# A change to a kernel

A Trainium2 kernel in raw Bass. Each change is traced through the code before it is run; then its result is given, and at the end why.

## The inputs

From the reference program:

~~~python
kernel_name = 'mk_macaron_d1_jaxref_r8_71a774'
~~~

The reference program's inputs, by name, type and shape:

~~~text
L0_attn_x: float32 [2, 2048, 256]
L0_attn_conv_w: float32 [3, 256, 192]
L0_attn_conv_b: float32 [192]
L0_attn_wq: float32 [64, 8, 64]
L0_attn_bq: float32 [8, 64]
L0_attn_wk: float32 [64, 8, 64]
L0_attn_bk: float32 [8, 64]
L0_attn_wv: float32 [64, 8, 64]
L0_attn_bv: float32 [8, 64]
L0_attn_wo: float32 [8, 64, 64]
L0_attn_bo: float32 [64]
L0_attn_proj_w: float32 [64, 256]
L0_attn_proj_b: float32 [256]
L0_ffn_gate_up_proj: float32 [8, 352, 256]
L0_ffn_down_proj: float32 [8, 256, 176]
L0_ffn_router_w: float32 [8, 256]
~~~

## The kernel

This version passes the check below. Parts that the changes do not touch are left out, as marked.

~~~python
from contextlib import ExitStack
import numpy as np
import concourse.bass as bass
from concourse import mybir
ALU = mybir.AluOpType
ACT = mybir.ActivationFunctionType
AX = mybir.AxisListType
F32 = mybir.dt.float32
F32R = mybir.dt.float32r
BF16 = mybir.dt.bfloat16
I32 = mybir.dt.int32
P = 128
BATCH, SEQ, D = 2, 2048, 256
TOKENS = BATCH * SEQ
TILES = TOKENS // P
DC = D // P
E, TOPK = 8, 2
H = 176
GU = 2 * H
HW = H // 2
HC = ((0, HW), (HW, HW))
EW = DC * GU + 2 * D
SLOT_TILES = (TOPK * TOKENS + E * (P - 1)) // P
SLOT_TILES += SLOT_TILES % 2
TAPS, W = 3, 64
NH, KD = 8, 64
SCALE = float(KD) ** -0.5
V_AT = TAPS * 2 * W
HEAD_AT = [4 * (h % 2) + h // 2 for h in range(NH)]
PRE, POST = 5, 3
GROUP = 8
GROUPS = TILES // GROUP
BATCHED = 4
EPS = 1e-5
MAGIC = 12582912.0
RSQRT_SEED = float(0x5F3759DF)
MASKED = -1e9
class Overlay:
    def __init__(self, tensor):
        self.tensor, self.at = tensor, 0
    def take(self, rows, n, width):
        first, self.at = self.at, self.at + n * width
        return self.tensor[0:rows, first:self.at].rearrange("p (n w) -> p n w", w=width)
class Steps:
    def __init__(self, eng, sem, gate=None):
        self.eng, self.sem, self.gate, self.n, self.loop = eng, sem, gate, 0, 0
    def did(self, instruction):
        instruction.then_inc(self.sem, 1)
        self.n += 1
    def wait(self):
        self.eng.wait_ge(self.sem, self.loop + self.n)
        if self.gate:
            self.eng.sem_inc(self.gate, 1)
    def enter(self, var, per_round):
        self.n0, self.per_round = self.n, per_round
        self.loop = var * per_round
    def leave(self, rounds):
        assert self.n == self.n0 + self.per_round, (self.n - self.n0, self.per_round)
        self.n, self.loop = self.n0 + rounds * self.per_round, 0
NEWTON = 1 + 3 * 4
def newton(eng, st, va, g, t):
    st.did(eng.tensor_scalar(g.bitcast(I32), va.bitcast(I32), -0.5, RSQRT_SEED, ALU.mult, ALU.add))
    st.wait()
    for _ in range(3):
        st.did(eng.tensor_tensor(t, g, g, ALU.mult))
        st.wait()
        st.did(eng.tensor_tensor(t, t, va, ALU.mult))
        st.wait()
        st.did(eng.tensor_scalar(t, t, -0.5, 1.5, ALU.mult, ALU.add))
        st.wait()
        st.did(eng.tensor_tensor(g, g, t, ALU.mult))
        st.wait()
def macaron_kernel(nc, x, conv_w, conv_b, wq, wk, wvT, wo, bq, bk, bo, proj_w, proj_b, gupT, dpT, rwT,
                   out, h_dram, y_dram):
    ctx = ExitStack()
    with ctx:
        def sb(name, shape, dt=F32):
            return ctx.enter_context(nc.sbuf_tensor(name, shape, dt))
        def pb(name, banks):
            return ctx.enter_context(nc.psum_tensor(name, [P, 512 * banks], F32))
        def sem(name):
            return ctx.enter_context(nc.semaphore(name))
# ... lines 83 to 86 left out
        rw_sb = sb("rw_sb", [P, DC * E])
# ... lines 88 to 95 left out
        proj_sb = sb("proj_sb", [W + 1, D])
# ... lines 97 to 111 left out
        rstd = sb("rstd", [P, GROUP])
        nt = sb("nt", [P, GROUP])
        shared = sb("shared", [P, 3584])
        hT_sb = sb("hT_sb", [P, 2, D])
        lg = sb("lg", [P, TILES, E])
# ... lines 117 to 143 left out
        RING = 4
        PAIRS = 4
        stage = sb("stage", [P, 2, RING], I32)
# ... lines 147 to 150 left out
        gate = in_experts.take(P, 2, H)
# ... lines 152 to 162 left out
        ha = in_attention.take(P, 2, D)
        xT = sb("xT", [P, 2, DC, P + TAPS - 1])
        qk = sb("qk", [W + 1, 2, P])
        vtap = sb("vtap", [W, P])
# ... lines 167 to 169 left out
        nmax = sb("nmax", [P, 2, NH])
        psums = sb("psums", [P, 2, NH])
        prec = sb("prec", [P, 2, NH])
        mhaT = sb("mhaT", [W + 1, P])
        hr = sb("hr", [P, 2, D])
        mv4 = sb("mv4", [P, 4, 2])
        var4 = sb("var4", [P, 4])
        nt4 = sb("nt4", [P, 4])
        rstd4 = sb("rstd4", [P, 4])
        shift4 = sb("shift4", [P, 4])
        A = pb("A", 1)
        B = pb("B", 1)
        CC = pb("CC", 2)
        F = pb("F", 1)
        SS = pb("SS", 2)
        G = pb("G", 1)
        loaded = sem("loaded")
        made = sem("made")
        const = sem("const")
# ... lines 189 to 193 left out
        low = sem("low")
        first = {n: sem(f"first_{n}") for n in "normed transposed copied stored".split()}
        last = {n: sem(f"last_{n}") for n in "g0 g1 g2 g3 combined gate".split()}
        x_in = [sem(f"x_in{g}") for g in range(GROUPS)]
        R = [dict() for _ in range(2)]
        for L in range(2):
            for n in ("logits", "picked", "diff", "expd", "counted", "tiles", "lanes", "numbered", "tabled", "table", "gate_pool",
                      "staged", "g0", "g1", "g2", "g3", "rowsT", "rowsT_hi", "rowsT_lo", "gu", "silu",
                      "hid", "hidT", "hidT_hi", "hidT_lo",
                      "y", "y_sb", "st0", "st1", "st2", "st3"):
                R[L][n] = sem(f"r{L}_{n}")
        T = {n: sem(f"a_{n}") for n in (
            "g0", "g1", "gate", "stage", "combined", "moments", "rstd", "normed", "xT", "hrT", "xT_sb",
            "hrT_sb", "halo", "conv", "qkv", "qh", "kh", "vh", "qh_sb", "kh_sb", "vo",
            "scores", "max", "exp", "rec", "norm", "prT", "prT_even", "prT_odd", "mha", "mhaT", "out", "logits", "res",
            "lg", "routed", "stored0", "stored1")}
        written = sem("written")
        rw_in = sem("rw_in")
        final = sem("final")
        passed_dve = sem("passed_dve")
        passed_pool = sem("passed_pool")
        ENGINES = 5
        block = ctx.enter_context(nc.Block())
# ... lines 217 to 219 left out
        w_view = w_lo[:, :].rearrange("p (e n) -> p e n", n=EW)
        loads = [(w_view[:, :, 0:DC * GU], gupT)]
        loads += [(w_view[0:HW, :, DC * GU + c * D:DC * GU + (c + 1) * D], dpT[o:o + w, :, :])
                  for c, (o, w) in enumerate(HC)]
        loads += [(conv_sb[:, :, :], conv_w), (convb_sb[:, 0:1], conv_b[0:2 * W, :]),
                  (convb_sb[W:2 * W, 1:2], conv_b[2 * W:3 * W, :]), (wqk_sb[0:W, 0, :], wq), (wqk_sb[W:W + 1, 0, :], bq),
                  (wqk_sb[0:W, 1, :], wk), (wqk_sb[W:W + 1, 1, :], bk), (wvT_sb[:, :, :], wvT),
                  (wo_sb[:, :, :], wo), (bo_sb[:, :], bo), (proj_sb[0:W, :], proj_w), (proj_sb[W:W + 1, :], proj_b)]
        N_CONST = 10 + BATCH + 4
        def weight_parts():
            for e in range(E):
                for rows_of, cols in ((P, slice(e * EW, e * EW + DC * GU)), (HW, slice(e * EW + DC * GU, (e + 1) * EW))):
                    yield w_lo[0:rows_of, cols], w_hi[0:rows_of, cols], w_lo[0:rows_of, cols].bitcast(F32R)
        def x_tile(t):
            return x_sb[:, bass.ds(t * D, D)]
        def after(eng, sem, n):
            if not isinstance(n, int) or n > 0:
                eng.wait_ge(sem, n)
        FIRST_TURN, LOOP_FROM, LOOP_TO, LAST_TURN = -PRE - 1, 4, TILES - PRE - 1, TILES + POST
        def turns(eng, turn, chain=None, per=0):
            for i in range(FIRST_TURN, LOOP_FROM):
                turn(i, i % 2)
            with eng.Fori(0, (LOOP_TO - LOOP_FROM) // 2) as j:
                if chain:
                    chain.enter(j, per)
                for u in range(2):
                    turn(LOOP_FROM + 2 * j + u, u)
            if chain:
                chain.leave((LOOP_TO - LOOP_FROM) // 2)
            for i in range(LOOP_TO, LAST_TURN):
                turn(i, i % 2)
        ROUNDS = (SLOT_TILES - 4) // RING
        def expert_steps(eng, step):
            for s in range(2):
                step(s, s, 0)
            with eng.Fori(0, ROUNDS) as j:
                for u in range(2, 2 + RING):
                    step(u, RING * j + u, j)
            for s in range(RING * ROUNDS + 2, SLOT_TILES + 2):
                step(s, s, 0)
        def is_tile(s):
            return not isinstance(s, int) or 0 <= s < SLOT_TILES
        def there(b):
            return not isinstance(b, int) or 0 <= b < TILES
        def upto(n):
            return min(n, TILES) if isinstance(n, int) else n
        def end_phase(eng, k):
            eng.drain().then_inc(phase, 1)
            eng.wait_ge(phase, ENGINES * (k + 1))
        @block.sync
        def _(sp):
            for g in range(GROUPS):
                sp.dma_start(x_view[:, g * GROUP:(g + 1) * GROUP, :], x_rows[:, g * GROUP:(g + 1) * GROUP, :]
                             ).then_inc(x_in[g], 16)
                if g == 0:
                    sp.dma_start(rw_sb[:, :], rwT).then_inc(rw_in, 16)
                    for dst, src in loads:
                        sp.dma_start(dst, src).then_inc(loaded, 16)
            def store_first():
                with sp.Fori(0, GROUPS) as g:
                    sp.wait_ge(first["normed"], GROUP * (g + 1))
                    sp.dma_start(h_dram[bass.ds(g * GROUP * P, GROUP * P), :].rearrange("(i p) d -> p i d", p=P),
                                 h_ring[:, :, :]).then_inc(first["stored"], 16)
                sp.wait_ge(first["stored"], 16 * GROUPS)
            def store_second():
                with sp.Fori(0, TILES // 2) as j:
                    for q in range(2):
                        sp.wait_ge(T["routed"], 2 * j + q + 1)
                        sp.dma_start(h_dram[bass.ds((2 * j + q) * P, P), :], hr[:, 1 - q, :]
                                     ).then_inc(T[f"stored{1 - q}"], 16)
                for q in range(2):
                    sp.wait_ge(T[f"stored{q}"], 16 * TILES // 2)
            def store_y(L):
                r = R[L]
                for u in range(RING):
                    sp.sem_inc(r[f"st{u}"], 16)
                with sp.Fori(0, SLOT_TILES // RING) as j:
                    for u in range(RING):
                        sp.wait_ge(r["y_sb"], RING * j + u + 1 + 2)
                        sp.dma_start(y_dram[bass.ds((RING * j + u) * P, P), :], y_sb[:, u, :]
                                     ).then_inc(r[f"st{u}"], 16)
                for u in range(RING):
                    sp.wait_ge(r[f"st{u}"], 16 * (SLOT_TILES // RING + 1))
            store_first()
            end_phase(sp, 0)
            end_phase(sp, 1)
            store_y(0)
            end_phase(sp, 2)
            store_second()
            end_phase(sp, 3)
            end_phase(sp, 4)
            store_y(1)
            end_phase(sp, 5)
            with sp.Fori(0, TILES // PAIRS) as g:
                sp.wait_ge(final, PAIRS * (g + 1))
                sp.dma_start(out_rows[:, bass.ds(g * PAIRS, PAIRS), :], x_view[:, bass.ds(g * PAIRS, PAIRS), :]
                             ).then_inc(written, 16)
            sp.wait_ge(written, 16 * (TILES // PAIRS))
        @block.gpsimd
        def _(pool):
            made_n = [0]
            def const_step(ins):
                ins.then_inc(made, 1)
                made_n[0] += 1
                pool.wait_ge(made, made_n[0])
# ... lines 325 to 347 left out
            def low_parts():
                for n, (whole, hi, lo) in enumerate(weight_parts()):
                    pool.wait_ge(high, n + 1)
                    pool.tensor_tensor(lo, whole, hi.bitcast(F32), ALU.subtract).then_inc(low, 1)
            def numbers(L):
                r = R[L]
                with pool.Fori(0, TILES // BATCHED // 2) as j:
                    for p in range(2):
                        pool.wait_ge(r["tiles"], 2 * j + p + 1)
                        for k in range(TOPK):
                            ins = pool.tensor_tensor(
                                tile_oh[:, p, k, :, :], tile_oh[:, p, k, :, :],
                                number[:, bass.ds((2 * j + p) * BATCHED, BATCHED)].unsqueeze(2)
                                .to_broadcast([P, BATCHED, SLOT_TILES]), ALU.mult)
                        ins.then_inc(r["numbered"], 1)
            def gather_rows(L):
                r = R[L]
                half = 2 * RING
                with pool.Fori(0, SLOT_TILES // half) as j:
                    for k in range(2):
                        pool.wait_ge(r["rowsT"], (2 * j + k) * RING + 1)
                        ids = tok_i[:, bass.ds((2 * j + k) * RING, RING)]
                        pool.tensor_copy(stage[:, k, :], ids).then_inc(r["staged"], 1)
                        pool.wait_ge(r["staged"], 2 * j + k + 1)
                        for u in range(RING):
# ... lines 373 to 378 left out
            def gather_pairs(L, z):
                r = R[L]
                with pool.Fori(0, TILES // PAIRS) as j:
                    for p in range(PAIRS):
                        pool.wait_ge(z["combined"], PAIRS * j + p + 1)
                        pool.tensor_copy(cstage[:, p, :], slot_i[:, :, bass.ds(PAIRS * j + p, 1)]
                                         .rearrange("p k a -> p (k a)")).then_inc(r["staged"], 1)
                        pool.wait_ge(r["staged"], SLOT_TILES // RING + PAIRS * j + p + 1)
                        pool.sem_inc(z["gate"], 1)
                        for k in range(TOPK):
                            pool.indirect_dma_start(
                                out=yg[:, p, k, :], out_offset=None, in_=y_dram[:, :],
                                in_offset=bass.IndirectOffsetOnAxis(ap=cstage[:, p, k:k + 1], axis=0)
                            ).then_inc(z[f"g{p}"], 16)
            def attention():
                t = T
                def turn(i, u):
                    if there(i):
                        pool.wait_ge(t["rec"], i + 1)
                        pool.tensor_tensor(pr[:, u, :, :], pr[:, u, :, :],
                                           prec[:, u, :].unsqueeze(2).to_broadcast([P, NH, P]),
                                           ALU.mult).then_inc(t["norm"], 1)
                    b, q = i + PRE + 1, (u + PRE + 1) % 2
                    if there(b):
                        after(pool, t["combined"], b - 1)
                        pool.tensor_copy(cstage[:, q, :], slot_i[:, :, bass.ds(b, 1)].rearrange("p k a -> p (k a)")
                                         ).then_inc(t["stage"], 1)
                        pool.wait_ge(t["stage"], b + 1)
                        pool.sem_inc(t["gate"], 1)
                        for k in range(TOPK):
                            pool.indirect_dma_start(
                                out=yg[:, q, k, :], out_offset=None, in_=y_dram[:, :],
                                in_offset=bass.IndirectOffsetOnAxis(ap=cstage[:, q, k:k + 1], axis=0)
                            ).then_inc(t[f"g{q}"], 16)
                    if u == 1:
                        pool.wait_ge(t["moments"], i - FIRST_TURN + 1)
                        after(pool, t["normed"], upto(i + 4))
                        after(pool, t["routed"], upto(i - 2))
                        pool.sem_inc(passed_pool, 1)
                        steps.did(pool.tensor_scalar(var4[:, :], mv4[:, :, 1], EPS, None, ALU.add))
                        steps.wait()
                        newton(pool, steps, var4[:, :], rstd4[:, :], nt4[:, :])
                        steps.did(pool.tensor_tensor(shift4[:, :], mv4[:, :, 0], rstd4[:, :], ALU.mult))
                        steps.wait()
                        steps.did(pool.tensor_scalar(shift4[:, :], shift4[:, :], -1.0, None, ALU.mult))
                        steps.wait()
                        pool.sem_inc(t["rstd"], 2)
                steps = Steps(pool, pool_steps, passed_pool)
                turns(pool, turn, steps, 3 + NEWTON)
            end_phase(pool, 0)
            low_parts()
            numbers(0)
            end_phase(pool, 1)
            gather_rows(0)
            end_phase(pool, 2)
            attention()
# ... lines 435 to 441 left out
        def _(a):
            def experts(r):
                a.sem_inc(r["rowsT_hi"], 2)
                a.sem_inc(r["hidT_hi"], 2)
                a.sem_inc(r["y_sb"], 2)
                def silu_s(p, s):
                    a.wait_ge(r["gu"], s + 1 + 2)
                    a.wait_ge(r["hid"], s + 1)
                    a.activation(gate[:, p, :], CC[:, 512 * p:512 * p + H], ACT.Silu).then_inc(r["silu"], 1)
                def rows_high(p, s):
                    a.wait_ge(r["rowsT"], s + 1 + RING)
                    a.wait_ge(r["gu"], s + 1)
                    a.activation(rowsT_hi[:, p, :], (A, B)[p][:, 0:D], ACT.Copy).then_inc(r["rowsT_hi"], 1)
                def hid_high(p, s):
                    a.wait_ge(r["hidT"], s + 1 + 2)
                    a.wait_ge(r["y"], s + 1)
                    a.activation(hidT_hi[:, p, :], (F, G)[p][0:HW, 0:2 * P], ACT.Copy).then_inc(r["hidT_hi"], 1)
                def y_s(u, s, round_):
                    a.wait_ge(r["y"], s + 1 + 2)
                    a.wait_ge(r[f"st{u % RING}"], 16 * (round_ + 1))
                    a.activation(y_sb[:, u % RING, :], SS[:, 512 * (u % 2):512 * (u % 2) + D], ACT.Copy
                                 ).then_inc(r["y_sb"], 1)
                a.preload_act_table(ACT.Silu)
                rows_high(0, 0)
                def step(u, s, j):
                    if is_tile(s + 1):
                        rows_high((u + 1) % 2, s + 1)
                    if is_tile(s):
                        silu_s(u % 2, s)
                    if is_tile(s - 1):
                        hid_high((u - 1) % 2, s - 1)
                    if is_tile(s - 2):
                        y_s(u - 2, s - 2, j + (u - 2) // RING)
                expert_steps(a, step)
            def attention():
                t = T
                def turn(i, u):
                    if there(i + 1):
                        b, q = i + 1, (u + 1) % 2
                        a.wait_ge(t["qh"], b + 1)
                        a.activation(qh, CC[:, 0:512], ACT.Copy, scale=SCALE).then_inc(t["qh_sb"], 1)
                        a.wait_ge(t["vh"], b + 1)
                        a.activation(vo[:, q, :], F[:, :], ACT.Copy).then_inc(t["vo"], 1)
                    if u == 0 and (there(i + 4) or there(i - POST) or there(i - POST + 1)):
                        a.wait_ge(t["rstd"], i - FIRST_TURN)
                        for b, dst, done, col in ((i + 3, ha, t["normed"], 0), (i - POST, hr, t["routed"], 2)):
                            for k in range(2):
                                if not there(b + k):
                                    continue
                                if col == 0:
                                    after(a, t["xT"], b + k - 1)
                                    place = 1 - k
                                else:
                                    after(a, t["hrT"], b + k - 1)
                                    after(a, t[f"stored{k}"], 8 * (b - 1 if k == 0 else b + 1))
                                    place = k
                                a.activation(dst[:, place, :], x_tile(b + k), ACT.Identity,
                                             bias=shift4[:, col + k:col + k + 1],
                                             scale=rstd4[:, col + k:col + k + 1]).then_inc(done, 1)
                    if there(i):
                        a.wait_ge(t["prT"], i + 1)
                        for half, done in enumerate(("prT_even", "prT_odd")):
                            a.activation(prT[:, 4 * half:4 * half + 4, :],
                                         CC[:, 512 * half:512 * (half + 1)].rearrange("p (h n) -> p h n", h=4),
                                         ACT.Copy).then_inc(t[done], 1)
                    if there(i + 3):
                        b, q = i + 3, (u + 3) % 2
                        a.wait_ge(t["xT"], b + 1)
                        if there(i - POST):
                            a.wait_ge(t["hrT"], i - POST + 1)
                        after(a, t["conv"], b - 1)
                        after(a, t["halo"], b - 1)
                        a.activation(xT[:, q, :, TAPS - 1:], A[:, 0:D].rearrange("p (c n) -> p c n", c=DC),
                                     ACT.Copy).then_inc(t["xT_sb"], 1)
                    if there(i - POST):
                        b = i - POST
                        a.wait_ge(t["hrT"], b + 1)
                        after(a, t["logits"], b)
                        a.activation(hT_sb[:, 0, :], A[:, D:2 * D], ACT.Copy).then_inc(t["hrT_sb"], 1)
                    if there(i + 1):
                        b, q = i + 1, (u + 1) % 2
                        a.wait_ge(t["max"], b + 1)
                        after(a, t["prT"], b - 1)
                        for h in range(NH):
                            e = a.activation(pr[:, q, h, :], SS[:, h * P:(h + 1) * P], ACT.Exp,
                                             bias=nmax[:, q, h:h + 1], accum_out=psums[:, q, h:h + 1])
                        e.then_inc(t["exp"], 1)
# ... lines 529 to 532 left out
            def first_copies():
                a.preload_act_table(ACT.Copy)
                with a.Fori(0, TILES // 2) as j:
                    for p in range(2):
                        a.wait_ge(first["transposed"], 2 * j + p + 1)
                        a.activation(hT_sb[:, p, :], (A, B)[p][:, 0:D], ACT.Copy).then_inc(first["copied"], 1)
            def difference(r):
                a.wait_ge(r["diff"], 1)
                a.activation(wtmp[:, 0, :], wtmp[:, 1, :], ACT.Exp).then_inc(r["expd"], 1)
# ... lines 542 to 557 left out
        def _(v):
# ... lines 559 to 563 left out
            v.wait_ge(const, 3)
            v.tensor_scalar(erank[:, :], iota_f[:, 0:E], -float(E), None, ALU.add).then_inc(const, 1)
            v.tensor_scalar(number[:, :], iota_f[:, 0:TILES], float(P), part_f[:, 0:1], ALU.mult, ALU.add
                            ).then_inc(const, 1)
            v.wait_ge(const, 5)
            v.memset(at_i[:, :], 0)
            def first_norm():
                for g in range(GROUPS):
                    v.wait_ge(x_in[g], 16)
                    for u in range(GROUP):
                        st.did(v.bn_stats(stats[:, u, :], x_tile(GROUP * g + u)))
                    st.wait()
                    v.sem_inc(passed_dve, 1)
                    for u in range(GROUP):
                        st.did(v.bn_aggr(mv[:, u, :], stats[:, u, :]))
                    st.wait()
                    st.did(v.tensor_scalar(var[:, :], mv[:, :, 1], EPS, None, ALU.add))
                    st.wait()
                    newton(v, st, var[:, :], rstd[:, :], nt[:, :])
                    if g:
                        v.wait_ge(first["stored"], 16 * g)
                    for u in range(GROUP):
                        if g:
                            v.wait_ge(first["transposed"], GROUP * (g - 1) + u + 1)
                        v.tensor_scalar(h_ring[:, u, :], x_tile(GROUP * g + u), mv[:, u, 0:1],
                                        rstd[:, u:u + 1], ALU.subtract, ALU.mult).then_inc(first["normed"], 1)
            def add_experts(z, t, q, rows_in):
                v.wait_ge(z[f"g{q}"], rows_in)
                for k in range(TOPK):
                    st.did(v.scalar_tensor_tensor(out=x_tile(t), in0=yg[:, q, k, :], scalar=wts[:, k, bass.ds(t, 1)],
                                                  in1=x_tile(t), op0=ALU.mult, op1=ALU.add))
                    st.wait()
                v.sem_inc(z["combined"], 1)
            def last_sum():
                v.sem_inc(last["combined"], PAIRS)
                with v.Fori(0, TILES // PAIRS) as j:
                    st.enter(j, PAIRS * TOPK)
                    for q in range(PAIRS):
                        add_experts(last, PAIRS * j + q, q, 16 * TOPK * (j + 1))
                        v.sem_inc(final, 1)
                st.leave(TILES // PAIRS)
            def route(L, from_psum):
                r = R[L]
                def step(i):
                    st.did(i)
                    st.wait()
                def over_e(ap):
                    return ap.unsqueeze(2).to_broadcast([P, TILES, E])
# ... lines 612 to 625 left out
                v.tensor_tensor(sel_bf[:, :].rearrange("p (i e) -> p i e", e=E), oh[:, 0, :, :], oh[:, 1, :, :],
                                ALU.add).then_inc(r["picked"], 1)
                v.tensor_tensor(wtmp[:, 1, :], top[:, 1, :], top[:, 0, :], ALU.subtract).then_inc(r["diff"], 1)
                v.wait_ge(r["counted"], 1)
# ... lines 630 to 684 left out
                def hid_s(p, s):
                    v.wait_ge(r["silu"], s + 1)
                    v.wait_ge(r["hidT"], s + 1)
                    v.tensor_tensor(hid[:, p, :], gate[:, p, :], CC[:, 512 * p + H:512 * p + GU], ALU.mult
                                    ).then_inc(r["hid"], 1)
                def rows_low(p, s):
                    v.wait_ge(r["rowsT_hi"], s + 1 + 2)
                    v.tensor_tensor(rowsT_lo[:, p, :], (A, B)[p][:, 0:D], rowsT_hi[:, p, :].bitcast(F32),
                                    ALU.subtract).then_inc(r["rowsT_lo"], 1)
                def hid_low(p, s):
                    v.wait_ge(r["hidT_hi"], s + 1 + 2)
                    v.tensor_tensor(hidT_lo[:, p, :], (F, G)[p][0:HW, 0:2 * P], hidT_hi[:, p, :].bitcast(F32),
                                    ALU.subtract).then_inc(r["hidT_lo"], 1)
                rows_low(0, 0)
                def step(u, s, j):
                    if is_tile(s + 1):
                        rows_low((u + 1) % 2, s + 1)
                    if is_tile(s):
                        hid_s(u % 2, s)
                    if is_tile(s - 1):
                        hid_low((u - 1) % 2, s - 1)
                expert_steps(v, step)
            def attention():
                t = T
                def stats_of(b, col):
                    st.did(v.bn_stats(stats[:, col, :], x_tile(b)))
                    st.wait()
                    v.sem_inc(passed_dve, 1)
                    st.did(v.bn_aggr(mv4[:, col, :], stats[:, col, :]))
                def turn(i, u):
                    if there(i):
                        v.wait_ge(t["exp"], i + 1)
                        v.reciprocal(prec[:, u, :], psums[:, u, :]).then_inc(t["rec"], 1)
                    if there(i + 2):
                        b, q = i + 2, u
                        v.wait_ge(t["xT_sb"], b + 1)
                        after(v, t["conv"], b)
                        v.tensor_scalar(xT[:, 1 - q, :, 0:TAPS - 1], xT[:, q, :, P:P + TAPS - 1],
                                        keep[:, bass.ds(b, 1)], None, ALU.mult).then_inc(t["halo"], 1)
                    if there(i + 1):
                        v.wait_ge(t["kh"], i + 2)
                        v.tensor_copy(kh, CC[:, 512:1024]).then_inc(t["kh_sb"], 1)
                    if there(i + PRE):
                        b, q = i + PRE, (u + PRE) % 2
                        add_experts(t, b, q, 8 * TOPK * (b - q + 2))
                        if u == 0:
                            after(v, t["rstd"], i - FIRST_TURN)
                            v.sem_inc(passed_dve, 1)
                        stats_of(b, u)
                    if there(i + 2):
                        v.wait_ge(t["conv"], i + 3)
                        v.tensor_scalar(qk[0:W, 0, :], B[0:W, 0:P], convb_sb[0:W, 0:1], None, ALU.add)
                        v.tensor_scalar(qk[0:W, 1, :], B[W:2 * W, 0:P], convb_sb[W:2 * W, 0:1], None, ALU.add)
                        st.did(v.tensor_scalar(vtap[:, :], B[W:2 * W, P + 1:2 * P + 1], convb_sb[W:2 * W, 1:2], None,
                                               ALU.add))
                        st.wait()
                        st.did(v.tensor_tensor(vT[:, :], B[0:W, P:2 * P], vtap[:, :], ALU.add))
                        st.wait()
                        st.did(v.tensor_copy(vT_hi[0:W, :], vT[:, :]))
                        st.wait()
                        v.tensor_tensor(vT_lo[0:W, :], vT[:, :], vT_hi[0:W, :].bitcast(F32), ALU.subtract
                                        ).then_inc(t["qkv"], 1)
                    if there(i + 1):
                        q = (u + 1) % 2
                        v.wait_ge(t["scores"], i + 2)
                        st.did(v.tensor_reduce(nmax[:, q, :], SS[:, :].rearrange("p (h s) -> p h s", s=P), AX.X,
                                               ALU.max))
                        st.wait()
                        v.tensor_scalar(nmax[:, q, :], nmax[:, q, :], -1.0, None, ALU.mult).then_inc(t["max"], 1)
                    if there(i - 1):
                        b = i - 1
                        v.wait_ge(t["out"], b + 1)
                        if there(i - POST):
                            v.wait_ge(t["logits"], i - POST + 1)
                        st.did(v.tensor_tensor(x_tile(b), x_tile(b), G[:, D:2 * D], ALU.add))
                        st.wait()
                        v.sem_inc(t["res"], 1)
                        if u == 0:
                            after(v, t["rstd"], i - FIRST_TURN)
                            v.sem_inc(passed_dve, 1)
                        stats_of(b, 2 + u)
                    if u == 1:
                        st.wait()
                        v.sem_inc(t["moments"], 2)
                    if there(i - POST):
                        b = i - POST
                        v.wait_ge(t["logits"], b + 1)
                        v.tensor_copy(lg[:, bass.ds(b, 1), :].rearrange("p a e -> p (a e)"), G[:, P:P + E]
                                      ).then_inc(t["lg"], 1)
                    if there(i):
                        v.wait_ge(t["mha"], i + 1)
                        v.tensor_scalar(mhaT[0:W, :], F[0:W, 0:P], bo_sb[:, 0:1], None, ALU.add
                                        ).then_inc(t["mhaT"], 1)
                v.wait_ge(wprep, 2)
                v.tensor_tensor(wvo_lo[:, :], A[0:W + 1, :], wvo_hi[:, :].bitcast(F32), ALU.subtract).then_inc(wprep, 1)
                st.did(v.memset(mv4[:, :, :], 1.0))
                v.memset(xT[:, 0, :, 0:TAPS - 1], 0.0).then_inc(const, 1)
                turns(v, turn, st, 2 * (TOPK + 2 + 3 + 2 + 2))
            first_norm()
            end_phase(v, 0)
            v.wait_ge(loaded, 16 * len(loads))
            route(0, True)
            end_phase(v, 1)
            experts(R[0])
# ... lines 789 to 797 left out
        def _(pe):
            held_regs = [pe.alloc_register(f"weights_held{u}") for u in range(2)]
            next_regs = [pe.alloc_register(f"weights_next{u}") for u in range(RING)]
            def weights_vo():
                for h in range(NH):
                    i = pe.matmul(A[0:W + 1, h * W:(h + 1) * W], wvT_sb[:, h, :], wo_sb[:, h, :], start=True, stop=True)
                i.then_inc(wprep, 1)
                pe.wait_ge(wprep, 3)
            def first_router():
                z = first
                def turn(u, t):
                    pe.wait_ge(z["normed"], t + 1)
                    pe.wait_ge(z["copied"], t + 1)
                    for c in range(DC):
                        i = pe.transpose((A, B)[u % 2][:, c * P:(c + 1) * P], h_ring[:, u, c * P:(c + 1) * P],
                                         ident[:, :])
                    i.then_inc(z["transposed"], 1)
                def logits(p, t):
                    pe.wait_ge(z["copied"], t + 3)
                    for c in range(DC):
                        pe.matmul(F[:, bass.ds(t * E, E)], hT_sb[:, p, c * P:(c + 1) * P], rw_sb[:, c * E:(c + 1) * E],
                                  start=(c == 0), stop=(c == DC - 1))
# ... lines 820 to 828 left out
            def route(L):
                r = R[L]
                pe.wait_ge(r["picked"], 1)
                pe.matmul(A[:, 0:TILES * E], before_bf[:, :], sel_bf[:, :], start=True, stop=True)
                pe.matmul(B[:, 0:TILES * E], ones_bf[:, :], sel_bf[:, :], start=True, stop=True).then_inc(r["counted"], 1)
                pe.matmul(G[:, 0:SLOT_TILES], zeros[:, 0:P], zeros[:, 0:SLOT_TILES], start=True, stop=False,
                          skip_group_check=True)
# ... lines 836 to 845 left out
                pe.matmul(G[:, 0:SLOT_TILES], zeros[:, 0:P], zeros[:, 0:SLOT_TILES], start=False, stop=True,
                          skip_group_check=True).then_inc(r["table"], 1)
            def experts(r):
                pe.sem_inc(r["rowsT"], RING)
# ... lines 850 to 852 left out
                def load_next(s):
                    pe.load(next_regs, at_i[0:1, bass.ds(s, RING)])
                def held(reg):
                    return pe.snap(reg, min_val=0, max_val=(E - 1) * EW)
                def turn_rows(u, s, grp):
                    pe.wait_ge(r[f"g{u % RING}"], 16 * (grp + 1))
                    pe.wait_ge(r["rowsT_lo"], s + 1)
                    for c in range(DC):
                        i = pe.transpose((A, B)[u % 2][:, c * P:(c + 1) * P], rows[:, u % RING, c * P:(c + 1) * P],
                                         ident[:, :])
                    i.then_inc(r["rowsT"], 1)
# ... lines 864 to 876 left out
                def turn_hid(u, s):
                    pe.wait_ge(r["hid"], s + 1 + 2)
                    pe.wait_ge(r["hidT_lo"], s + 1)
                    for c, (o, w) in enumerate(HC):
                        i = pe.transpose((F, G)[u % 2][0:w, c * P:(c + 1) * P], hid[:, u % 2, o:o + w], ident[:, :])
                    i.then_inc(r["hidT"], 1)
# ... lines 883 to 896 left out
                def step(u, s, j, at_s, at_done):
                    if is_tile(s + 1):
                        turn_rows(u + 1, s + 1, j + (u + 1) // RING)
                    if is_tile(s):
                        gate_up(u, s, at_s)
                    if is_tile(s - 1):
                        turn_hid(u - 1, s - 1)
                    if is_tile(s - 2):
                        down(u - 2, s - 2, at_done)
# ... lines 906 to 923 left out
            def attention():
                t = T
                def turn(i, u):
                    if there(i + 1):
                        b, q = i + 1, (u + 1) % 2
                        pe.wait_ge(t["qkv"], b + 1)
                        after(pe, t["prT_odd"], i)
                        for n, done in enumerate(("qh", "kh")):
                            for m in range(4):
                                x = pe.matmul(CC[:, 512 * n + m * P:512 * n + (m + 1) * P],
                                              wqk_sb[:, n, m * P:(m + 1) * P], qk[:, n, :], start=True, stop=True)
                            x.then_inc(t[done], 1)
                        after(pe, t["mhaT"], i)
                        after(pe, t["vo"], b)
                        for n, (part, weights) in enumerate(((vT_hi, wvo_hi), (vT_hi, wvo_lo), (vT_lo, wvo_hi))):
                            x = pe.matmul(F[:, :], part[:, :], weights[:, :], start=(n == 0), stop=(n == 2))
                        x.then_inc(t["vh"], 1)
                    if there(i + 2):
                        b, q = i + 2, u
                        pe.wait_ge(t["xT_sb"], b + 1)
                        after(pe, t["halo"], b)
                        after(pe, t["qkv"], b)
                        for c in range(DC):
                            for k in range(TAPS):
                                pe.matmul(B[:, 0:P], conv_sb[:, c, k * P:(k + 1) * P], xT[:, q, c, k:k + P],
                                          start=(c == 0 and k == 0), stop=(c == DC - 1 and k == TAPS - 1))
                        for c in range(DC):
                            pe.matmul(B[:, P:2 * P + 1], conv_sb[:, c, V_AT:V_AT + P], xT[:, q, c, 0:P + 1],
                                      start=(c == 0), stop=False, skip_group_check=True)
                        for c in range(DC):
                            x = pe.matmul(B[0:W, P:2 * P], conv_sb[:, c, V_AT + P:], xT[:, q, c, TAPS - 1:],
                                          start=False, stop=(c == DC - 1), skip_group_check=True)
                        x.then_inc(t["conv"], 1)
                    if there(i + 1):
                        b = i + 1
                        pe.wait_ge(t["qh_sb"], b + 1)
                        pe.wait_ge(t["kh_sb"], b + 1)
                        after(pe, t["exp"], b)
                        for m in range(2):
                            pe.matmul(SS[:, 512 * m:512 * (m + 1)], ident_bf[:, :], mask_bf[:, :], start=True,
                                      stop=False, skip_group_check=True)
                        for h in range(NH):
                            lo, at, m = KD * (h % 2), HEAD_AT[h], h // 2
# ... lines 967 to 975 left out
                    if there(i + 3):
                        b, q = i + 3, (u + 1) % 2
                        pe.wait_ge(t["normed"], b + 1)
                        after(pe, t["xT_sb"], b)
                        after(pe, t["hrT_sb"], i - POST)
                        for c in range(DC):
                            x = pe.transpose(A[:, c * P:(c + 1) * P], ha[:, q, c * P:(c + 1) * P], ident[:, :])
                        x.then_inc(t["xT"], 1)
                    if there(i - POST):
                        b, q = i - POST, (u + POST) % 2
                        pe.wait_ge(t["routed"], b + 1)
                        after(pe, t["hrT_sb"], b)
                        if not there(i + 3):
                            pe.wait_ge(t["xT_sb"], TILES)
                        for c in range(DC):
                            x = pe.transpose(A[:, D + c * P:D + (c + 1) * P], hr[:, u, c * P:(c + 1) * P],
                                             ident[:, :])
                        x.then_inc(t["hrT"], 1)
                    after(pe, t["res"], upto(i - 1))
                    after(pe, t["lg"], i - POST)
                    if there(i - 1):
                        pe.wait_ge(t["mhaT"], i)
                        pe.matmul(G[:, D:2 * D], mhaT[:, :], proj_sb[:, :], start=True, stop=True
                                  ).then_inc(t["out"], 1)
                    if there(i - POST):
                        pe.wait_ge(t["hrT_sb"], i - POST + 1)
                        for c in range(DC):
                            x = pe.matmul(G[:, P:P + E], hT_sb[:, 0, c * P:(c + 1) * P], rw_sb[:, c * E:(c + 1) * E],
                                          start=(c == 0), stop=(c == DC - 1))
                        x.then_inc(t["logits"], 1)
                    if there(i):
                        pe.wait_ge(t["vo"], i + 2 if there(i + 1) else i + 1)
                        for n, h in enumerate(list(range(0, NH, 2)) + list(range(1, NH, 2))):
                            pe.wait_ge(t["prT_even" if n < 4 else "prT_odd"], i + 1)
                            x = pe.matmul(F[0:W, 0:P], vo[:, u, h * W:(h + 1) * W], prT[:, HEAD_AT[h], :],
                                          start=(n == 0), stop=(n == NH - 1))
                        x.then_inc(t["mha"], 1)
                turns(pe, turn)
            pe.wait_ge(rw_in, 16)
            pe.wait_ge(const, 5)
            first_router()
            pe.wait_ge(loaded, 16 * len(loads))
            end_phase(pe, 0)
            route(0)
            pe.wait_ge(low, 2 * E)
            end_phase(pe, 1)
            experts(R[0])
# ... lines 1023 to 1031 left out
def kernel(**inputs):
# ... lines 1033 to 1057 left out
    for name, v in f32.items():
        v = _np.ascontiguousarray(v)
        arrays[f"in_{name}_dram"] = v
        args.append(nc.dram_tensor(f"in_{name}_dram", v.shape, _mybir.dt.from_np(v.dtype), kind="ExternalInput").ap())
    args.append(nc.dram_tensor("out_0_dram", (BATCH, SEQ, D), F32, kind="ExternalOutput").ap())
    args.append(nc.dram_tensor("h_rows", (TOKENS, D), F32, kind="Internal").ap())
    args.append(nc.dram_tensor("y_rows", (SLOT_TILES * P, D), F32, kind="Internal").ap())
# ... lines 1065 to 1068 left out
~~~

## The check

Each version is built for the chip and then run in the instruction-level simulator with its race detector on. The run must end, and the outputs must be finite and agree with the reference within bounds. A version can fail by a data race, a semaphore race, a deadlock, NaN or inf, wrong values, a read of memory that it has not written, or a refusal by the build. The simulator fills memory that was never written with NaN and refuses most reads of bytes that still belong to an earlier tile.

## Change 1, to the kernel above

~~~diff
--- before.py
+++ after.py
@@ -25,9 +25,10 @@
 TAPS, W = 3, 64
 NH, KD = 8, 64
 SCALE = float(KD) ** -0.5
+LG_AT = 3 * P
 V_AT = TAPS * 2 * W
 HEAD_AT = [4 * (h % 2) + h // 2 for h in range(NH)]
-PRE, POST = 5, 3
+PRE, POST = 6, 4
 GROUP = 8
 GROUPS = TILES // GROUP
 BATCHED = 4
@@ -176,6 +177,7 @@
         var4 = sb("var4", [P, 4])
         nt4 = sb("nt4", [P, 4])
         rstd4 = sb("rstd4", [P, 4])
+        minus4 = sb("minus4", [P, 4])
         shift4 = sb("shift4", [P, 4])
         A = pb("A", 1)
         B = pb("B", 1)
@@ -203,7 +205,7 @@
                       "y", "y_sb", "st0", "st1", "st2", "st3"):
                 R[L][n] = sem(f"r{L}_{n}")
         T = {n: sem(f"a_{n}") for n in (
-            "g0", "g1", "gate", "stage", "combined", "moments", "rstd", "normed", "xT", "hrT", "xT_sb",
+            "g0", "g1", "gate", "stage", "combined", "moments", "taken", "rstd", "normed", "xT", "hrT", "xT_sb",
             "hrT_sb", "halo", "conv", "qkv", "qh", "kh", "vh", "qh_sb", "kh_sb", "vo",
             "scores", "max", "exp", "rec", "norm", "prT", "prT_even", "prT_odd", "mha", "mhaT", "out", "logits", "res",
             "lg", "routed", "stored0", "stored1")}
@@ -235,7 +237,7 @@
         def after(eng, sem, n):
             if not isinstance(n, int) or n > 0:
                 eng.wait_ge(sem, n)
-        FIRST_TURN, LOOP_FROM, LOOP_TO, LAST_TURN = -PRE - 1, 4, TILES - PRE - 1, TILES + POST
+        FIRST_TURN, LOOP_FROM, LOOP_TO, LAST_TURN = -PRE - 1, 6, TILES - PRE - 2, TILES + POST
         def turns(eng, turn, chain=None, per=0):
             for i in range(FIRST_TURN, LOOP_FROM):
                 turn(i, i % 2)
@@ -285,8 +287,8 @@
                 with sp.Fori(0, TILES // 2) as j:
                     for q in range(2):
                         sp.wait_ge(T["routed"], 2 * j + q + 1)
-                        sp.dma_start(h_dram[bass.ds((2 * j + q) * P, P), :], hr[:, 1 - q, :]
-                                     ).then_inc(T[f"stored{1 - q}"], 16)
+                        sp.dma_start(h_dram[bass.ds((2 * j + q) * P, P), :], hr[:, q, :]
+                                     ).then_inc(T[f"stored{q}"], 16)
                 for q in range(2):
                     sp.wait_ge(T[f"stored{q}"], 16 * TILES // 2)
             def store_y(L):
@@ -410,19 +412,21 @@
                                 out=yg[:, q, k, :], out_offset=None, in_=y_dram[:, :],
                                 in_offset=bass.IndirectOffsetOnAxis(ap=cstage[:, q, k:k + 1], axis=0)
                             ).then_inc(t[f"g{q}"], 16)
+                    if u == 0:
+                        after(pool, t["normed"], upto(i + 4))
+                        after(pool, t["routed"], upto(i - 3))
+                        pool.sem_inc(passed_pool, 1)
+                        newton(pool, steps, var4[:, :], rstd4[:, :], nt4[:, :])
+                        steps.did(pool.tensor_tensor(shift4[:, :], minus4[:, :], rstd4[:, :], ALU.mult))
+                        steps.wait()
+                        pool.sem_inc(t["rstd"], 2)
                     if u == 1:
-                        pool.wait_ge(t["moments"], i - FIRST_TURN + 1)
-                        after(pool, t["normed"], upto(i + 4))
-                        after(pool, t["routed"], upto(i - 2))
+                        pool.wait_ge(t["moments"], i - FIRST_TURN + 2)
                         pool.sem_inc(passed_pool, 1)
                         steps.did(pool.tensor_scalar(var4[:, :], mv4[:, :, 1], EPS, None, ALU.add))
+                        steps.did(pool.tensor_scalar(minus4[:, :], mv4[:, :, 0], -1.0, None, ALU.mult))
                         steps.wait()
-                        newton(pool, steps, var4[:, :], rstd4[:, :], nt4[:, :])
-                        steps.did(pool.tensor_tensor(shift4[:, :], mv4[:, :, 0], rstd4[:, :], ALU.mult))
-                        steps.wait()
-                        steps.did(pool.tensor_scalar(shift4[:, :], shift4[:, :], -1.0, None, ALU.mult))
-                        steps.wait()
-                        pool.sem_inc(t["rstd"], 2)
+                        pool.sem_inc(t["taken"], 2)
                 steps = Steps(pool, pool_steps, passed_pool)
                 turns(pool, turn, steps, 3 + NEWTON)
             end_phase(pool, 0)
@@ -482,7 +486,7 @@
                         a.activation(qh, CC[:, 0:512], ACT.Copy, scale=SCALE).then_inc(t["qh_sb"], 1)
                         a.wait_ge(t["vh"], b + 1)
                         a.activation(vo[:, q, :], F[:, :], ACT.Copy).then_inc(t["vo"], 1)
-                    if u == 0 and (there(i + 4) or there(i - POST) or there(i - POST + 1)):
+                    if u == 1 and (there(i + 4) or there(i - POST) or there(i - POST + 1)):
                         a.wait_ge(t["rstd"], i - FIRST_TURN)
                         for b, dst, done, col in ((i + 3, ha, t["normed"], 0), (i - POST, hr, t["routed"], 2)):
                             for k in range(2):
@@ -490,11 +494,11 @@
                                     continue
                                 if col == 0:
                                     after(a, t["xT"], b + k - 1)
-                                    place = 1 - k
+                                    place = k
                                 else:
                                     after(a, t["hrT"], b + k - 1)
-                                    after(a, t[f"stored{k}"], 8 * (b - 1 if k == 0 else b + 1))
-                                    place = k
+                                    place = 1 - k
+                                    after(a, t[f"stored{place}"], 8 * (b - 1 if k == 0 else b + 1))
                                 a.activation(dst[:, place, :], x_tile(b + k), ACT.Identity,
                                              bias=shift4[:, col + k:col + k + 1],
                                              scale=rstd4[:, col + k:col + k + 1]).then_inc(done, 1)
@@ -728,7 +732,7 @@
                         b, q = i + PRE, (u + PRE) % 2
                         add_experts(t, b, q, 8 * TOPK * (b - q + 2))
                         if u == 0:
-                            after(v, t["rstd"], i - FIRST_TURN)
+                            after(v, t["taken"], i - FIRST_TURN + 1)
                             v.sem_inc(passed_dve, 1)
                         stats_of(b, u)
                     if there(i + 2):
@@ -754,27 +758,25 @@
                     if there(i - 1):
                         b = i - 1
                         v.wait_ge(t["out"], b + 1)
-                        if there(i - POST):
-                            v.wait_ge(t["logits"], i - POST + 1)
-                        st.did(v.tensor_tensor(x_tile(b), x_tile(b), G[:, D:2 * D], ALU.add))
+                        st.did(v.tensor_tensor(x_tile(b), x_tile(b), G[:, 0:D], ALU.add))
                         st.wait()
                         v.sem_inc(t["res"], 1)
                         if u == 0:
-                            after(v, t["rstd"], i - FIRST_TURN)
+                            after(v, t["taken"], i - FIRST_TURN + 1)
                             v.sem_inc(passed_dve, 1)
                         stats_of(b, 2 + u)
                     if u == 1:
                         st.wait()
                         v.sem_inc(t["moments"], 2)
-                    if there(i - POST):
-                        b = i - POST
-                        v.wait_ge(t["logits"], b + 1)
-                        v.tensor_copy(lg[:, bass.ds(b, 1), :].rearrange("p a e -> p (a e)"), G[:, P:P + E]
-                                      ).then_inc(t["lg"], 1)
                     if there(i):
                         v.wait_ge(t["mha"], i + 1)
                         v.tensor_scalar(mhaT[0:W, :], F[0:W, 0:P], bo_sb[:, 0:1], None, ALU.add
                                         ).then_inc(t["mhaT"], 1)
+                    if there(i - POST):
+                        b = i - POST
+                        v.wait_ge(t["logits"], b + 1)
+                        v.tensor_copy(lg[:, bass.ds(b, 1), :].rearrange("p a e -> p (a e)"), B[:, LG_AT:LG_AT + E]
+                                      ).then_inc(t["lg"], 1)
                 v.wait_ge(wprep, 2)
                 v.tensor_tensor(wvo_lo[:, :], A[0:W + 1, :], wvo_hi[:, :].bitcast(F32), ALU.subtract).then_inc(wprep, 1)
                 st.did(v.memset(mv4[:, :, :], 1.0))
@@ -943,6 +945,7 @@
                         pe.wait_ge(t["xT_sb"], b + 1)
                         after(pe, t["halo"], b)
                         after(pe, t["qkv"], b)
+                        after(pe, t["lg"], i - POST)
                         for c in range(DC):
                             for k in range(TAPS):
                                 pe.matmul(B[:, 0:P], conv_sb[:, c, k * P:(k + 1) * P], xT[:, q, c, k:k + P],
@@ -991,18 +994,11 @@
                             x = pe.transpose(A[:, D + c * P:D + (c + 1) * P], hr[:, u, c * P:(c + 1) * P],
                                              ident[:, :])
                         x.then_inc(t["hrT"], 1)
-                    after(pe, t["res"], upto(i - 1))
-                    after(pe, t["lg"], i - POST)
                     if there(i - 1):
+                        after(pe, t["res"], i - 1)
                         pe.wait_ge(t["mhaT"], i)
-                        pe.matmul(G[:, D:2 * D], mhaT[:, :], proj_sb[:, :], start=True, stop=True
+                        pe.matmul(G[:, 0:D], mhaT[:, :], proj_sb[:, :], start=True, stop=True
                                   ).then_inc(t["out"], 1)
-                    if there(i - POST):
-                        pe.wait_ge(t["hrT_sb"], i - POST + 1)
-                        for c in range(DC):
-                            x = pe.matmul(G[:, P:P + E], hT_sb[:, 0, c * P:(c + 1) * P], rw_sb[:, c * E:(c + 1) * E],
-                                          start=(c == 0), stop=(c == DC - 1))
-                        x.then_inc(t["logits"], 1)
                     if there(i):
                         pe.wait_ge(t["vo"], i + 2 if there(i + 1) else i + 1)
                         for n, h in enumerate(list(range(0, NH, 2)) + list(range(1, NH, 2))):
@@ -1010,6 +1006,16 @@
                             x = pe.matmul(F[0:W, 0:P], vo[:, u, h * W:(h + 1) * W], prT[:, HEAD_AT[h], :],
                                           start=(n == 0), stop=(n == NH - 1))
                         x.then_inc(t["mha"], 1)
+                    if there(i - POST):
+                        pe.wait_ge(t["hrT_sb"], i - POST + 1)
+                        if there(i + 2):
+                            pe.wait_ge(t["qkv"], i + 3)
+                        else:
+                            after(pe, t["lg"], i - POST)
+                        for c in range(DC):
+                            x = pe.matmul(B[:, LG_AT:LG_AT + E], hT_sb[:, 0, c * P:(c + 1) * P],
+                                          rw_sb[:, c * E:(c + 1) * E], start=(c == 0), stop=(c == DC - 1))
+                        x.then_inc(t["logits"], 1)
                 turns(pe, turn)
             pe.wait_ge(rw_in, 16)
             pe.wait_ge(const, 5)
~~~

### Trace

**Step 1, the hunks.**
- Constants: `LG_AT = 384`; PRE 5→6, POST 3→4.
- New SBUF `minus4` [P,4] (16 bytes per partition); new semaphore `taken`.
- Loop bounds: FIRST_TURN = -7, loop 6..23, tail 24..35.
- `store_second` reads `hr[:, q]` and raises `stored{q}`.
- Pool: the moments chain splits. Odd turns make `var4` and `minus4` and raise `taken`; even turns run Newton and `shift4` and raise `rstd`.
- ACT: the normalising block moves to u == 1; places swap for `ha` and `hr`.
- DVE: waits on `rstd` become waits on `taken`; the residual reads `G[:, 0:D]` without a `logits` wait; the `lg` copy reads B and moves behind `mhaT`.
- PE: conv gains a `lg` wait; out goes to `G[:, 0:D]`; logits go to `B[:, 384:392]` at the end of the turn, with a `qkv` or `lg` wait.

**Step 2, loop bounds.** Do parity and trip counts hold? -7 % 2 = 1, so the first turn is odd. The loop has 18 turns, 9 rounds, and starts at 6 (u=0). At i=23 Pool's `b = i + PRE + 1` is 30 and at i=6 `i - POST` is 2, so every symbolic `there` is true in fact. The tail starts at 24, even, and ends with 35, where b=31 is routed. All 32 tiles are covered.

**Step 3, chain counts.** Pool per round: 13 Newton + 1 shift + 2 odd-turn operations = 16 = `3 + NEWTON`. DVE per turn: 2+2+3+1+1+2 = 11, giving 22, the passed value. Neither assertion in `leave` fires.

**Step 4, moments and `taken`.** DVE raises `moments` by 2 each odd turn, so after turn i it is i+9. Pool waits `i - FIRST_TURN + 2` = i+9. At -7 this is 2, and `mv4` holds the memset 1.0, made complete by `st.wait()` before the increment. Pool then raises `taken` to i+9. In the next even turn e=i+1 DVE waits `e - FIRST_TURN + 1` = e+8 = i+9, met exactly. Turn -6 waits for 2; a middle turn 10 waits for 18, given by turn 9. Could an odd turn write `mv4` without a preceding wait? Its first col-1 write is turn -5, after the wait at -6; its first col-3 write is turn 1, after turn 0 waited under `there(i + PRE)`. Turn 31 follows turn 30's wait. Closed.

**Step 5, Pool buffers.** `var4` and `minus4` are written by two operations with one wait after both; they are independent and each reads `mv4`. Newton in the next turn reads `var4` after that wait. The next odd turn rewrites both only after Newton and `shift4` have been waited for. The product `minus4*rstd4` is -mean·rstd, with the sign kept. All operands are SBUF, legal for Pool.

Can Newton overwrite `rstd4` while ACT reads it? Even turn i waits `normed` i+4 and `routed` i-3. ACT turn i-1 makes tiles i+2, i+3 (normed i+4) and i-5, i-4 (routed i-3). At i=-2 that is normed 2, from turn -3; at i=4 routed 1, from turn 3; at i=34 routed 31, from turn 33. `upto` caps normed at 32. All are reached by an ACT turn that needs only Pool turn i-2.

**Step 6, which tiles the factors belong to.** ACT turn i odd waits `rstd` ≥ i+7. Even turns -6..i-1 give exactly i+7. That batch took moments at turn i-2, with col 0 and 1 from tiles (i-3)+6 = i+3 and (i-2)+6 = i+4, and col 2 and 3 from residual tiles i-4 and i-3. ACT uses `i + 3` and `i - POST` as bases. They match. At -3 tiles 0,1 use `rstd` 4; at 3 only routed tile 0 exists on that side (b=-1 is skipped); at 35 tile 31 waits for 42, given by turn 34.

**Step 7, slots of `ha` and `hr`.** i+3 is even, so `place = k` puts even tiles in 0; PE reads `ha[:, q]` with q=(u+1)%2, the parity of i+3. For hr, tile i-4 is odd and goes to `1 - k` = 1; PE reads `hr[:, u]` for i-4, same parity, and SP reads `hr[:, q]` for tile 2j+q. For the store wait, an odd tile b needs (b-1)/2 stores, 8(b-1); even tile b+1 needs 8(b+1). Both are the written values. PE reuse waits: `hrT` ≥ b+k-1 and `xT` ≥ b+k-1 cover tile t-2, already transposed by PE turn i-1. No race and no cycle.

**Step 8, gathers.** Pool issues tile i+7 to q=(u+7)%2; DVE takes tile i+6 from q=u. The wait `16*(b-q+2)` equals 32·((b-q)/2+1). Tile 0 is gathered in turn -7 and added in -6. Reuse of `yg` waits `combined` ≥ b-1, reached in DVE turn i-1.

**Step 9, G.** The removed `logits` wait kept DVE's G read off PE's G write. Logits no longer use G, so in the printed lines of the attention phase only out writes it. PE waits `res` ≥ i-1, meaning tile i-2 was read, before writing tile i-1. The dropped `upto` is harmless inside `there(i-1)`. Part of PE's turn and four ACT lines are left out, so other G use is not visible there.

**Step 10, bank B.** Bytes 1536..1568 lie inside the 2 KiB bank, beyond conv's columns 0..256. The Trainium skill says a starting matmul clears written bits over the whole bank and quadrants, not data. Does this break the conv group? Its last `stop` precedes logits in PE order, and the two logits matmuls are contiguous, so no group is open.

Does PE logits collide with DVE reads? With `there(i+2)` PE waits `qkv` ≥ i+3, raised after DVE's three direct B reads and the `vT` operation. The previous `lg` read was covered by conv's wait `lg` ≥ i-POST in the same turn. For i=30 on, turn 29 already waited `qkv` 32, and the else branch waits `lg` ≥ i-4. Next turn's conv waits `lg` ≥ i-3, that is tile i-4 copied. DVE's qkv reads follow `conv`, which follows the older logits in PE order. Every pair in B is ordered.

**Step 11, deadlock.** Question: does the late logits cycle with DVE? DVE turn i ends with mhaT then lg. PE needs `qkv` i+3 (DVE, earlier in the turn) and `hrT_sb` (ACT). ACT's `hrT_sb` waits `hrT`, PE's earlier block, and `logits` ≥ b from turn i-1. PE's next vh waits `mhaT`, which no longer sits behind lg. PE's hrT needs `routed`, from ACT turn i or i-1 with `rstd` from a past Pool turn. Pool's odd-turn moments wait depends on out of the same turn, which needs only the norm issued at Pool's turn start. Dependencies run forward only.

**Step 12, bank A and tails.** ACT's xT read waits `hrT` i-3 and PE's next transpose waits `hrT_sb` i-3; from 29 on `xT_sb` 32. These follow POST consistently. Semaphores visible or inferable number near 130, against the 256 on the core, of which some are reserved.

**Step 13, forecast.** No fault was found. The riskiest new access is the logits write into bank B beside DVE's qkv reads, closed by `pe.wait_ge(t["qkv"], i + 3)` together with conv's `after(pe, t["lg"], i - POST)`. The remaining risk lies in left-out lines that might use G. The version is expected to pass.

Verdict before the run: it passes the check (chance of passing: 90 in 100).

### Result

The version passed the check.

## Why change 1 passed

A near version failed with a data race:

~~~text
PsumBankConflict: PSUM bank conflict (core 0): PE WRITE(B) and the earlier DVE READ(B) both use PSUM bank 1, partitions 0-31, and nothing orders them: the earlier instruction is DVE instruction #1085 and engine PE is only synchronized with DVE instructions through #1084.
Prior Instruction I-3610 : DVE TensorCopy wait:S[a_logits]>=28 out=[dt.float32@lg_set+216:[[256, 128], [1, 8]]] in=[dt.float32@B_set+384:[[512, 128], [1, 8]]]  update:S[a_lg]++1
[cut]
~~~

From that version to this one:

~~~diff
--- before.py
+++ after.py
@@ -238,5 +238,5 @@
             if not isinstance(n, int) or n > 0:
                 eng.wait_ge(sem, n)
-        FIRST_TURN, LOOP_FROM, LOOP_TO, LAST_TURN = -PRE - 1, 4, TILES - PRE - 2, TILES + POST
+        FIRST_TURN, LOOP_FROM, LOOP_TO, LAST_TURN = -PRE - 1, 6, TILES - PRE - 2, TILES + POST
         def turns(eng, turn, chain=None, per=0):
             for i in range(FIRST_TURN, LOOP_FROM):
@@ -1011,4 +1011,6 @@
                         if there(i + 2):
                             pe.wait_ge(t["qkv"], i + 3)
+                        else:
+                            after(pe, t["lg"], i - POST)
                         for c in range(DC):
                             x = pe.matmul(B[:, LG_AT:LG_AT + E], hT_sb[:, 0, c * P:(c + 1) * P],
~~~

PE now writes logits into bank B, and DVE copies them out last in its turn. While conv runs, `after(pe, t["lg"], i - POST)` before it covers the previous copy. Conv stops after turn 29, because `there(i + 2)` is false from turn 30, so the `else` branch must cover it: `after(pe, t["lg"], i - POST)`.

The near version lacked that branch. Its message names the DVE copy waiting `S[a_logits]>=28` with output offset 216 = 27·8, which is tile 27 in DVE turn 31. The PE write is not named. It is likely the tile 28 logits matmul in turn 32.

In that turn PE waits `mhaT` ≥ 32 and `res` ≥ 31. DVE raises both before the copy, which fits "only synchronized with DVE instructions through #1084" against #1085. `hrT_sb` comes from ACT and says nothing of the copy. Turn 30 was safe without the branch: `kh_sb` ≥ 32 comes from DVE turn 30, after tile 25's copy. Turn 31 was likely safe through `rec` and `norm`, but the PE lines there are left out.

With the branch, turn 32 waits `lg` ≥ 28. The rule is the message's: two engines on one PSUM bank need an order. The Trainium skill states the same per bank and quadrant. The other hunk, the loop's start, does not bear on this tail pair.

On a chip. No chip run of this version is shown, and a pass in the simulator leaves that open.

The trace in hindsight. The forecast was right. Step 10 decided it: it cites "the else branch waits `lg` ≥ i-4", the line the near run shows to be needed. Step 13 credits the `qkv` wait and conv's `lg` wait instead, which do not cover turn 32.

Step 5 is false in "needs only Pool turn i-2": ACT's block also waits `xT`, `hrT` and `stored`.

Step 11 is false in "needs only the norm issued at Pool's turn start": out waits `mhaT` ≥ i and `res` ≥ i-1, and the moments also wait for gathered rows.

Step 9 rested on left-out lines for other uses of G, and step 12 on partly inferred semaphores. The pass settles both, and the absence of deadlock, for the simulator.

To carry over. When a matmul output moves into a PSUM bank that another pipeline stage guards, check the tail turns in which that stage no longer runs. Each write there needs a wait that covers the last reader, on it or on something that follows from the signal of a later compute instruction or drain of that engine, not only on something that engine signals earlier in its turn.
